# A change to a kernel

A Trainium2 kernel in raw Bass. Each change is traced through the code before it is run; then its result is given, and at the end why.

## The inputs

The reference program's inputs, by name, type and shape:

~~~text
L0_attn_x: float32 [4, 256, 256]
L0_attn_Wq: float32 [256, 2048]
L0_attn_bq: float32 [2048]
L0_attn_Wk: float32 [256, 2048]
L0_attn_bk: float32 [2048]
L0_attn_Wv: float32 [256, 2048]
L0_attn_bv: float32 [2048]
L0_attn_Wo: float32 [2048, 256]
L0_attn_bo: float32 [256]
L0_ffn_gate_w: float32 [8, 256]
L0_ffn_shared_wg: float32 [352, 256]
L0_ffn_shared_wu: float32 [352, 256]
L0_ffn_shared_wd: float32 [256, 352]
L0_ffn_exp_wg: float32 [8, 176, 256]
L0_ffn_exp_wu: float32 [8, 176, 256]
L0_ffn_exp_wd: float32 [8, 256, 176]
L1_attn_qkv_w: float32 [3072, 256]
L1_attn_qkv_b: float32 [3072]
L1_attn_out_w: float32 [256, 2048]
L1_attn_out_b: float32 [256]
L1_attn_sinks: float32 [32]
L1_ffn_gate_w: float32 [16, 256]
L1_ffn_gate_b: float32 [16]
L1_ffn_w1: float32 [16, 176, 256]
L1_ffn_b1: float32 [16, 176]
L1_ffn_w2: float32 [16, 256, 176]
L1_ffn_b2: float32 [16, 256]
L1_ffn_w3: float32 [16, 176, 256]
L1_ffn_b3: float32 [16, 176]
L1_ffn_ws1: float32 [352, 256]
L1_ffn_bs1: float32 [352]
L1_ffn_ws2: float32 [256, 352]
L1_ffn_bs2: float32 [256]
L1_ffn_ws3: float32 [352, 256]
L1_ffn_bs3: float32 [352]
~~~

## The kernel

This version passes the check below. Parts that the changes do not touch are left out, as marked.

~~~python
import math
from contextlib import ExitStack
import concourse.bass as bass
import numpy as np
from concourse import mybir
F32 = mybir.dt.float32
F32R = mybir.dt.float32r
BF16 = mybir.dt.bfloat16
ALU = mybir.AluOpType
ACT = mybir.ActivationFunctionType
AX = mybir.AxisListType
P = 128
B, T, D = 4, 256, 256
TOK = B * T
NT = TOK // P
KD = D // P
HALF = TOK // 2
# ... lines 18 to 20 left out
FF = 176
E = (8, 16)
TOPK = (2, 6)
NJ = tuple(-(-(e + 2) * FF // P) for e in E)
ROUTE_SCALE0 = 2.5
EPS = 1e-5
SCALE0 = 1.0 / math.sqrt(DH0)
MASKED = -1e30
PAD = -1e30
CHOSEN = 1e30
WQ, WKV, WOC, WFF, WQKV = 512, 1024, 1024, 896, 768
# ... lines 32 to 35 left out
N_Q0, N_KV0, N_OUT, N_QKV1 = 8, 8, 4, 8
AT_Q0 = 0
AT_KV0 = AT_Q0 + N_Q0
# ... lines 39 to 44 stand in the diff
    with ExitStack() as ctx:
        def sb(name, shape, dt=F32):
            return ctx.enter_context(nc.sbuf_tensor(name, shape, dt))
        sems = {}
        def sem(name):
            if name not in sems:
                sems[name] = ctx.enter_context(nc.semaphore(name))
            return sems[name]
        xres = sb("xres", [P, NT, D])
        xt_hi = sb("xt_hi", [P, KD, TOK], F32R)
        xt_lo = sb("xt_lo", [P, KD, TOK], F32R)
# ... lines 56 to 60 left out
        ident = sb("ident", [P, P])
        ident_r = sb("ident_r", [P, P], F32R)
        ident_b = sb("ident_b", [P, P], BF16)
        mask_b = sb("mask_b", [P, 2 * P], BF16)
        zeros_b = sb("zeros_b", [P, HALF], BF16)
        eps_c = sb("eps_c", [P, 1])
        warm = sb("warm", [P, 2])
        bq_c, bq_s, bk_c, bv_c = (sb(n, [P, H0]) for n in ("bq_c", "bq_s", "bk_c", "bv_c"))
        bo_c = sb("bo_c", [P, 2, KD])
        b1_c = [sb(f"b1_c{l}", [P, NJ[l]]) for l in (0, 1)]
        b3_c = [sb(f"b3_c{l}", [P, NJ[l]]) for l in (0, 1)]
        b2_f = sb("b2_f", [P, D])
        b2_hi = sb("b2_hi", [P, D], F32R)
        b2_st = sb("b2_st", [P, D], F32R)
        gate_f = sb("gate_f", [P, 2, KD * P])
        gate_hi = sb("gate_hi", [P, 2, KD * P], F32R)
        gate_lo = sb("gate_lo", [P, 2, KD * P], F32R)
        gate_b_c = sb("gate_b_c", [P, E[1]])
# ... lines 79 to 83 left out
        mv = sb("mv", [P, NT, 2])
        std = sb("std", [P, NT])
        rstd = sb("rstd", [P, NT])
        lg = sb("lg", [P, NT, E[1]])
        val = sb("val", [P, NT, E[1] + 8])
        rep = sb("rep", [P, NT, E[1] + 8])
        top8 = sb("top8", [P, NT, 8])
        red = sb("red", [P, 4, NT])
        prob = sb("prob", [P, NT, E[1]])
        cw = sb("cw", [P, NT, E[1]])
        cw_s = sb("cw_s", [P, NT, P], F32R)
# ... lines 95 to 100 left out
        vp = sb("vp", [P, NT, 3 * DH1])
# ... lines 102 to 107 left out
        kt1, qt1, prb2, pt2, qkb, ra, rb, qkr = group(
            kt1=([P, 2, TOK], F32), qt1=([P, 2, TOK], F32), prb2=([P, 2, 2, 3 * P], F32), pt2=([P, 2, 2, 3 * P], F32),
            qkb=([P, 2, QK1], F32), ra=([P, 2, QK1], F32), rb=([P, 2, QK1], F32), qkr=([P, 4, QKV1], F32))
        with nc.sbuf_tensor("xn", [P, NT, D], F32) as xn, nc.sbuf_tensor("lg_t", [P, TOK], F32) as lg_t, \
                nc.sbuf_tensor("s_t", [P, KD, TOK], F32) as s_t:
            o_hi, o_lo, mask_f = group(o_hi=([P, 2, TOK], F32R), o_lo=([P, 2, TOK], F32R), mask_f=([P, 2 * P], F32))
            sg, hf, hw, h_hi, h_lo = group(
                sg=([P, 2, HALF], F32), hf=([P, 2, HALF], F32), hw=([P, 2, HALF], F32),
# ... lines 116 to 126 stand in the diff
        def load_chunk(sp, src, n_static, n, slot, width):
            if n_static is None or n_static >= 2:
                sp.wait_ge(w_split, n - 1)
            sp.dma_start(raw[:, slot, 0:width], src).then_inc(w_in[slot], 16)
        def split_chunk(pool, n_static, n, pair, slot, width, hi_only=0):
            pool.wait_ge(w_in[slot], pair * 16 + 16)
            if n_static is None or n_static >= 2:
                wait_apart(pool, w_used, n - 1)
            nc.gpsimd.tensor_copy(w_hi[:, slot, 0:width], raw[:, slot, 0:width]).then_inc(w_half, 1)
            pool.wait_ge(w_half, n + 1)
            nc.gpsimd.tensor_tensor(w_lo[:, slot, 0:width - hi_only], raw[:, slot, 0:width - hi_only],
                                    w_hi[:, slot, 0:width - hi_only].bitcast(F32), ALU.subtract).then_inc(w_split, 1)
        def mm3(dst, l_hi, l_lo, r_hi, r_lo, start, stop):
            nc.tensor.matmul(dst, l_hi, r_hi, start=start, stop=False)
            nc.tensor.matmul(dst, l_hi, r_lo, start=False, stop=False)
            return nc.tensor.matmul(dst, l_lo, r_hi, start=False, stop=stop)
# ... lines 143 to 149 left out
        def proj_tok(dst, slot, col, width, t):
            for k in range(KD):
                c = col + k * width
                last = mm3(dst, xt_hi[:, k, t * P:(t + 1) * P], xt_lo[:, k, t * P:(t + 1) * P],
                           w_hi[:, slot, c:c + width], w_lo[:, slot, c:c + width], k == 0, k == KD - 1)
            return last
        def groups(eng, body):
            body(0, 0, first=True)
            with eng.Fori(0, N_KV0 // 2 - 1) as i:
                body(i * 2 + 1, 1)
                body(i * 2 + 2, 0)
            body(N_KV0 - 1, 1, last=True)
# ... lines 162 to 173 stand in the diff
                             (cos_c[:, 0, :], rope_cos[0]), (cos_c[:, 1, :], rope_cos[1]),
                             (sin_c[:, 0, :], rope_sin[0]), (sin_c[:, 1, :], rope_sin[1])):
                sp.dma_start(dst, src).then_inc(s_small, 16)
            def stream(src, at, first, pairs, width, odd=0):
                with sp.Fori(first, pairs) as i:
                    for slot in (0, 1):
                        load_chunk(sp, src[bass.ds(i * 2 + slot, 1)].rearrange("a p n -> (a p) n"),
# ... lines 181 to 189 left out
            sp.wait_ge(w_rest, 2)
            stream(wo[1], AT_OUT[1], 1, N_OUT // 2, WOC)
            stream(wff[1], AT_FF[1], 0, NJ[1] // 2, WFF, odd=NJ[1] % 2)
            for half in (0, 1):
                sp.wait_ge(sem("res1"), 2 * half + 2)
                sp.dma_start(out.rearrange("(t p) d -> p t d", p=P)[:, half * 4:half * 4 + 4, :],
                             xres[:, half * 4:half * 4 + 4, :]).then_inc(s_out, 16)
# ... lines 197 to 228 stand in the diff
            def split_high(n, pair, slot, width):
                pool.wait_ge(w_in[slot], pair * 16 + 16)
                wait_apart(pool, w_used, n - 1)
                nc.gpsimd.tensor_copy(w_hi[:, slot, 0:width], raw[:, slot, 0:width]).then_inc(w_half, 1)
            def split_low(n, slot, width):
# ... lines 234 to 239 stand in the diff
            def heads0(g, par, first=False, last=False):
# ... lines 241 to 294 left out
            def rope(g, t):
# ... lines 296 to 306 left out
                nc.gpsimd.tensor_tensor(qkr[:, t % 4, QK1:QKV1], ra[:, t % 2, M1 * DH1:QK1], rb[:, t % 2, M1 * DH1:QK1],
                                        ALU.add).then_inc(sem("roped"), 1)
# ... lines 309 to 324 left out
            nc.gpsimd.tensor_tensor(w_lo[:, 0, WQKV:WOC], raw[:, 0, WQKV:WOC],
                                    w_hi[:, 0, WQKV:WOC].bitcast(F32), ALU.subtract).then_inc(w_rest, 1)
            split_out(1)
# ... lines 328 to 335 stand in the diff
                        last = nc.tensor.transpose(ps[:, k + 2 * (t // 4), (t % 4) * P:(t % 4 + 1) * P],
# ... lines 337 to 354 stand in the diff
                pe.wait_ge(sem(f"normed{parts}"), U + 1)
                for hh in range(parts):
                    for c in range(3):
                        last = nc.tensor.transpose(ps[:, bank + hh, c * P:(c + 1) * P],
                                                   prb[parts][:, u % 2, hh, c * P:(c + 1) * P], ident[:])
                last.then_inc(sem(f"p_t{parts}"), 1)
            def out_projection(l):
                for bank in range(4):
                    nc.tensor.matmul(ps[:, bank, :], zeros_b[:, 0:P], zeros_b[:], start=True, stop=False)
                with pe.Fori(0, N_OUT // 2) as i:
                    for slot in (0, 1):
# ... lines 366 to 368 left out
                        for r in range(4):
# ... lines 370 to 376 left out
                            last.then_inc(sem(f"o_used{l}") if r < 3 else w_used, 1)
# ... lines 378 to 380 left out
            def experts(l):
# ... lines 382 to 387 left out
                pe.wait_ge(sem("b2"), 2)
# ... lines 389 to 407 left out
                def down(j, slot, half, st, stop=False):
# ... lines 409 to 415 left out
                    last.then_inc(w_used if half else sem(f"h_used{l}"), 1)
# ... lines 417 to 431 left out
            def gate_and_back(l):
                for half in (0, 1):
                    pe.wait_ge(sem(f"prod{l}"), 2 * half + 2)
                    for t in range(4):
                        for m in range(KD):
                            c = (half * 4 + t) * P
                            last = nc.tensor.transpose(ps[:, 4 + half * 2 + t // 2, (t % 2) * D + m * P:(t % 2) * D + (m + 1) * P],
# ... lines 439 to 455 stand in the diff
            def keys0(g, par, hh, half, n, first=False):
                if not first:
                    pe.wait_ge(sem("k0"), g * 4 + n)
                proj(ps[:, 6, :], par, hh * KD * P, P, P, half).then_inc(sem("k0_ps"), 1)
            def values0(g, par, n, first=False):
# ... lines 461 to 463 left out
                proj_tok(ps[:, 7, T:2 * T], par, 4 * P, T, 2 * n + 1).then_inc(sem("v0_ps") if n < 3 else w_used, 1)
# ... lines 465 to 489 left out
            def transposed0(g, v, first):
# ... lines 491 to 496 stand in the diff
            values0(0, 0, 0, first=True)
# ... lines 498 to 522 left out
            pe.wait_ge(sem("o_evac1"), N_KV0 * UNITS)
# ... lines 524 to 531 stand in the diff
                proj_tok(ps[:, 7, 0:QKV1], par, 0, QKV1, t).then_inc(sem("qkv1_ps") if t < NT - 1 else w_used, 1)
            def transposed_qk(g, b):
                pe.wait_ge(sem("roped"), g * 8 + (2 * b + 2))
                for t in (2 * b, 2 * b + 1):
                    for c in range(3):
                        at = (c % 2) * T + (t % 2) * P
                        last = nc.tensor.transpose(ps[:, 4 + c // 2, at:at + P], qkr[:, t % 4, c * P:(c + 1) * P], ident[:])
# ... lines 539 to 543 left out
                    pe.wait_ge(sem("kt1"), g * 8 + (2 * b + 2))
# ... lines 545 to 559 left out
                pe.wait_ge(sem("kt1"), g * 8 + 2 * qk_done)
                transposes_of(v, g * 8 + v, 2, 4)
            def heads_out1(g, v, first):
# ... lines 563 to 566 left out
                for hh in (0, 1):
                    c = slice(DH1 * (1 - hh), DH1 * (1 - hh) + P)
                    nc.tensor.matmul(ps[:, 6, 0:T], vp[:, 2 * b, c], pt2[:, v % 2, hh, 0:T], start=hh == 0, stop=False)
                    last = nc.tensor.matmul(ps[:, 6, P:T], vp[:, 2 * b + 1, c], pt2[:, v % 2, hh, T:3 * P],
# ... lines 571 to 580 stand in the diff
                        if not (first and v < 3):
# ... lines 582 to 603 left out
            experts(1)
            gate_and_back(1)
        @block.scalar
# ... lines 607 to 633 stand in the diff
                    act.wait_ge(sem(f"p_t{parts}"), g * 8 + (u - 1))
                for hh in range(parts):
                    bank = u % 2 if parts == 1 else (u % 2) * 2 + hh
                    for qt in (0, 1):
                        c = slice(0, P) if qt == 0 else slice(P, 3 * P)
                        last = nc.scalar.activation(prb[parts][:, u % 2, hh, c], ps[:, bank, c], ACT.Exp,
                                                    bias=negmax[:, u % 2, qt, hh:hh + 1], scale=1.0,
# ... lines 641 to 672 left out
            def experts(l):
                act.wait_ge(sem(f"cw_tp{l}"), 1)
                for half in (0, 1):
                    nc.scalar.activation(cw_t[:, half * HALF:(half + 1) * HALF], ps[:, 4 + half, :], ACT.Copy)\
                        .then_inc(sem(f"cw_t{l}"), 1)
                load_table(ACT.Silu)
                def silu(j, half, st):
                    if not (isinstance(st, int) and st < 2):
                        act.wait_ge(sem(f"gu{l}"), st - 1)
                    wait_apart(act, sem(f"g{l}"), st + 1)
                    nc.scalar.activation(sg[:, half, :], ps[:, 4 if half == 0 else 7, :], ACT.Silu,
                                         bias=b1_c[l][:, bass.ds(j, 1)], scale=1.0).then_inc(sem(f"silu{l}"), 1)
                def high(j, half, st):
                    act.wait_ge(sem(f"gw{l}"), st + 1)
                    if not (isinstance(st, int) and st < 2):
                        if half:
                            act.wait_ge(w_used, j + AT_FF[l])
                        else:
                            act.wait_ge(sem(f"h_used{l}"), j)
                    nc.scalar.activation(h_hi[:, half, :], hw[:, half, :], ACT.Copy).then_inc(sem(f"h_hi{l}"), 1)
                def four(i, first):
                    for k in range(4):
                        st = k if first else i * 4 + k
                        j = (0 if first else i * 2) + k // 2
                        silu(j, k % 2, st)
                        high(j, k % 2, st)
                four(0, True)
                steps = 2 * NJ[l]
                with act.Fori(1, steps // 4) as i:
                    four(i, False)
# ... lines 703 to 732 stand in the diff
                                     bias=bk_c[:, bass.ds((g + n // 4) * 2 + hh, 1)], scale=1.0).then_inc(sem("k0"), 1)
# ... lines 734 to 745 left out
            for v in (6, 7):
# ... lines 747 to 753 stand in the diff
                nc.scalar.activation(qt1[:, :, b * T:(b + 1) * T], ps[:, 4, :].rearrange("p (c t) -> p c t", c=2), ACT.Copy)\
                    .then_inc(sem("qt1"), 1)
            queries1(0, 0)
            def heads1(g, par, first=False, last=False):
                for v in range(UNITS):
                    if v % 2 and not (last and v == 7):
                        queries1(g + 1 if v == 7 else g, (v + 1) // 2 % 4)
# ... lines 761 to 766 stand in the diff
            out_projection(1)
            experts(1)
        @block.vector
        def _(dve):
            def heads(l, i, r):
                if l == 0:
                    return qo[:].rearrange("p (b h t) -> p b h t", b=B, t=T)[:, :, bass.ds(i * 8 + r, 1), :]\
# ... lines 774 to 867 stand in the diff
                dve.wait_ge(sem(f"scores{parts}"), U + 1)
                b0 = u % 2 if parts == 1 else (u % 2) * 2
                nc.vector.tensor_reduce(negmax[:, u % 2, 0, 0:parts], ps[:, b0:b0 + parts, 0:P], AX.X, ALU.max, negate=True)\
                    .then_inc(sem(f"negmax{parts}"), 1)
                last = nc.vector.tensor_reduce(negmax[:, u % 2, 1, 0:parts], ps[:, b0:b0 + parts, P:3 * P], AX.X, ALU.max,
# ... lines 873 to 879 left out
            def normalised(g, u, parts):
                U = g * 8 + u
                dve.wait_ge(sem(f"exp{parts}"), U + 1)
                src = rsum[:, u % 2, :, 0:parts]
                if parts == 2:
                    nc.vector.tensor_tensor(den[:, u % 2], rsum[:, u % 2], sink_e[:, u % 2], ALU.add).then_inc(sem("den2"), 1)
                    dve.wait_ge(sem("den2"), U + 1)
                    src = den[:, u % 2]
                nc.vector.reciprocal(rinv[:, u % 2, :, 0:parts], src).then_inc(sem(f"recip{parts}"), 1)
# ... lines 889 to 902 left out
            def experts(l):
                def step(j, half, st):
                    first = isinstance(st, int) and st < 2
                    dve.wait_ge(sem(f"silu{l}"), st + 1)
                    dve.wait_ge(sem(f"u{l}"), st + 1)
                    nc.vector.scalar_tensor_tensor(hf[:, half, :], ps[:, 5, :], b3_c[l][:, bass.ds(j, 1)], sg[:, half, :],
                                                   ALU.add, ALU.mult).then_inc(sem(f"gu{l}"), 1)
                    dve.wait_ge(sem(f"gu{l}"), st + 1)
                    dve.wait_ge(sem(f"wr{l}"), st + 1)
                    if not first:
                        dve.wait_ge(sem(f"h_hi{l}"), st - 1)
                    nc.vector.tensor_tensor(hw[:, half, :], ps[:, 6, :], hf[:, half, :], ALU.mult).then_inc(sem(f"gw{l}"), 1)
                    dve.wait_ge(sem(f"h_hi{l}"), st + 1)
                    nc.vector.tensor_tensor(h_lo[:, half, :], hw[:, half, :], h_hi[:, half, :].bitcast(F32), ALU.subtract)\
                        .then_inc(sem(f"h_lo{l}"), 1)
                def four(i, first):
                    for k in range(4):
                        step((0 if first else i * 2) + k // 2, k % 2, k if first else i * 4 + k)
                four(0, True)
                steps = 2 * NJ[l]
                with dve.Fori(1, steps // 4) as i:
                    four(i, False)
                for st in range(steps // 4 * 4, steps):
                    step(st // 2, st % 2, st)
                for half in (0, 1):
                    for m in range(KD):
                        dve.wait_ge(sem(f"gate{l}"), 2 * half + m + 1)
                        h = slice(half * HALF, (half + 1) * HALF)
                        nc.vector.tensor_tensor(s_t[:, m, h], s_t[:, m, h],
                                                xn[:, half * 4 + m * 2:half * 4 + m * 2 + 2, :].rearrange("p a b -> p (a b)"),
                                                ALU.mult).then_inc(sem(f"prod{l}"), 1)
                for n in range(4):
# ... lines 935 to 950 stand in the diff
                    else:
                        dve.wait_ge(sem("q0_ps1"), i * 2 + (c // 2 + 1))
                    nc.vector.tensor_scalar(q_view[:, HALF:TOK, bass.ds(i * 4 + c, 1)].rearrange("p t c -> p (t c)"),
# ... lines 954 to 959 stand in the diff
                else:
                    dve.wait_ge(w_used, g + (AT_KV0 + 1))
                nc.vector.tensor_copy(v0[:, 2 * n:2 * n + 2, :].rearrange("p a b -> p (a b)"), ps[:, 7, :]).then_inc(sem("v0"), 1)
            def results0(g, v):
# ... lines 964 to 966 left out
                nc.vector.tensor_scalar(qo[:, bass.ds(g_of * 2 * T + (b * H0 * T + hh * T), T)], ps[:, 4 + v % 2, 0:T],
                                        bv_c[:, bass.ds(g_of * 2 + hh, 1)], None, ALU.add).then_inc(sem("o_evac1"), 1)
# ... lines 969 to 981 left out
            normalised(N_KV0 - 1, 7, 1)
# ... lines 983 to 993 stand in the diff
                    dve.wait_ge(sem("qkv1_ps"), g * 7 + (t + 1))
                else:
                    dve.wait_ge(w_used, g + (AT_QKV1 + 1))
                if not (isinstance(g, int) and g == 0 and t < 2):
                    dve.wait_ge(sem("roped"), N - 1)
                bias = bqkv_c[:, bass.ds(g * QKV1, QKV1)]
                nc.vector.tensor_tensor(qkb[:, t % 2, :], ps[:, 7, 0:QK1], bias[:, 0:QK1], ALU.add).then_inc(sem("qkb"), 1)
# ... lines 1001 to 1003 left out
                nc.vector.tensor_tensor(ra[:, t % 2, :], qkb[:, t % 2, :], cos_c[:, t % 2, :], ALU.mult).then_inc(sem("rope_cos"), 1)
# ... lines 1005 to 1008 left out
                    nc.vector.tensor_copy(kt1[rows, a, b * T:(b + 1) * T], ps[rows, 5, 0:T]).then_inc(sem("kt1"), 1)
# ... lines 1010 to 1018 left out
            def heads1(g, par, first=False, last=False):
                for v in range(UNITS):
# ... lines 1021 to 1026 left out
                        results1(g, v - 3)
                    if v < 4:
# ... lines 1029 to 1034 stand in the diff
                results1(N_QKV1 - 1, v)
            out_projection(1)
            experts(1)
# ... lines 1038 to 1093 left out
    gates = np.zeros((2, KD, P, P), np.float32)
# ... lines 1095 to 1132 left out
~~~

## The check

Each version is built for the chip and then run in the instruction-level simulator with its race detector on. The run must end, and the outputs must be finite and agree with the reference within bounds. A version can fail by a data race, a semaphore race, a deadlock, NaN or inf, wrong values, a read of memory that it has not written, or a refusal by the build. The simulator fills memory that was never written with NaN and refuses most reads of bytes that still belong to an earlier tile.

## Change 1, to the kernel above

~~~diff
--- before.py
+++ after.py
@@ -39,6 +39,7 @@
 AT_OUT = (AT_KV0 + N_KV0, AT_KV0 + N_KV0 + N_OUT + NJ[0] + N_QKV1)
 AT_FF = (AT_OUT[0] + N_OUT, AT_OUT[1] + N_OUT)
 AT_QKV1 = AT_FF[0] + NJ[0]
+LOGITS = (4, 0)
 assert all(n % 2 == 0 for n in (AT_KV0, *AT_OUT, *AT_FF, AT_QKV1))
 def program(nc, x, wq0, wkv0, bq0, bk0, bv0, wo, bo, wff, b1, b3, b2, gates, gate_b,
             wqkv1, bqkv1, sinks, rope_cos, rope_sin, out):
@@ -116,11 +117,12 @@
                 h_hi=([P, 2, HALF], F32R), h_lo=([P, 2, HALF], F32R))
         prb, pt = {1: prb1, 2: prb2}, {1: pt1, 2: pt2}
         ps = ctx.enter_context(nc.psum_tensor("ps", [P, 8, 512], F32))
-        s_x, s_small, s_out = sem("x_in"), sem("small_in"), sem("out_written")
+        s_x, s_out = sem("x_in"), sem("out_written")
+        s_first, s_small = sem("first_small_in"), sem("small_in")
         w_in = [sem("w_in0"), sem("w_in1")]
         w_half, w_split, w_used = sem("w_half"), sem("w_split"), sem("w_used")
         w_rest = sem("w_rest")
-        NSMALL = 18
+        NFIRST, NSMALL = 4, 14
         def wait_apart(eng, semaphore, value):
             eng.wait_ge(semaphore, value)
             eng.sem_inc(sem("waits_apart"), 1)
@@ -162,12 +164,16 @@
         block = ctx.enter_context(nc.Block())
         @block.sync
         def _(sp):
-            sp.dma_start(xres[:, :, :], x.rearrange("(t p) d -> p t d", p=P)).then_inc(s_x, 16)
+            x_tiles = x.rearrange("(t p) d -> p t d", p=P)
+            sp.dma_start(xres[:, 0:4, :], x_tiles[:, 0:4, :]).then_inc(s_x, 16)
             load_chunk(sp, wq0[0], 0, 0, 0, WQ)
+            sp.wait_ge(s_x, 16)
+            sp.dma_start(xres[:, 4:8, :], x_tiles[:, 4:8, :]).then_inc(s_x, 16)
+            for dst, src in ((bq_c[:], bq0), (gate_f[:, 0, :], gates[0]), (gate_f[:, 1, :], gates[1]), (b2_f[:], b2)):
+                sp.dma_start(dst, src).then_inc(s_first, 16)
             load_chunk(sp, wq0[1], 1, 1, 1, WQ)
-            for dst, src in ((bq_c[:], bq0), (bk_c[:], bk0), (bv_c[:], bv0), (bo_c[:], bo),
+            for dst, src in ((bk_c[:], bk0), (bv_c[:], bv0), (bo_c[:], bo),
                              (b1_c[0][:], b1[0]), (b1_c[1][:], b1[1]), (b3_c[0][:], b3[0]), (b3_c[1][:], b3[1]),
-                             (b2_f[:], b2), (gate_f[:, 0, :], gates[0]), (gate_f[:, 1, :], gates[1]),
                              (gate_b_c[:], gate_b.to_broadcast([P, E[1]])),
                              (bqkv_c[:], bqkv1.to_broadcast([P, G1 * QKV1])),
                              (sinks_c[:], sinks.to_broadcast([P, G1 * M1])),
@@ -197,32 +203,31 @@
             sp.wait_ge(s_out, 32)
         @block.gpsimd
         def _(pool):
-            consts = sem("consts")
-            nc.gpsimd.memset(ident[:], 0.0).then_inc(consts, 1)
-            nc.gpsimd.memset(mask_f[:], 0.0).then_inc(consts, 1)
-            nc.gpsimd.memset(eps_c[:], EPS).then_inc(consts, 1)
-            pool.wait_ge(consts, 3)
+            masks = sem("masks")
+            nc.gpsimd.memset(ident[:], 0.0).then_inc(sem("ident"), 1)
+            nc.gpsimd.memset(eps_c[:], EPS).then_inc(sem("eps"), 1)
+            pool.wait_ge(sem("ident"), 1)
             nc.gpsimd.affine_select(out=ident[:], in_=ident[:], compare_op=ALU.not_equal, fill=1.0,
-                                    base=0, pattern=[[-1, P]], channel_multiplier=1).then_inc(consts, 1)
+                                    base=0, pattern=[[-1, P]], channel_multiplier=1).then_inc(sem("ident"), 1)
+            split_chunk(pool, 0, 0, 0, 0, WQ)
+            pool.wait_ge(s_first, 16 * NFIRST)
+            nc.gpsimd.tensor_scalar(bq_s[:], bq_c[:], SCALE0, None, ALU.mult).then_inc(sem("bq_s"), 1)
+            nc.gpsimd.tensor_copy(gate_hi[:], gate_f[:]).then_inc(sem("gates"), 1)
+            pool.wait_ge(sem("gates"), 1)
+            nc.gpsimd.tensor_tensor(gate_lo[:], gate_f[:], gate_hi[:].bitcast(F32), ALU.subtract).then_inc(sem("gates"), 1)
+            split_chunk(pool, 1, 1, 0, 1, WQ)
+            nc.gpsimd.memset(mask_f[:], 0.0).then_inc(masks, 1)
+            pool.wait_ge(masks, 1)
             nc.gpsimd.affine_select(out=mask_f[:, 0:P], in_=mask_f[:, 0:P], compare_op=ALU.is_gt, fill=MASKED,
-                                    base=0, pattern=[[1, P]], channel_multiplier=-1).then_inc(consts, 1)
+                                    base=0, pattern=[[1, P]], channel_multiplier=-1).then_inc(masks, 1)
             nc.gpsimd.affine_select(out=mask_f[:, P:2 * P], in_=mask_f[:, P:2 * P], compare_op=ALU.is_ge, fill=MASKED,
-                                    base=0, pattern=[[-1, P]], channel_multiplier=1).then_inc(consts, 1)
-            pool.wait_ge(consts, 6)
-            nc.gpsimd.tensor_copy(ident_r[:], ident[:]).then_inc(consts, 1)
-            nc.gpsimd.tensor_copy(ident_b[:], ident[:]).then_inc(consts, 1)
-            nc.gpsimd.tensor_copy(mask_b[:], mask_f[:]).then_inc(consts, 1)
-            nc.gpsimd.memset(zeros_b[:], 0.0).then_inc(consts, 1)
-            nc.gpsimd.memset(cw_s[:].bitcast(F32), 0.0).then_inc(consts, 1)
-            nc.gpsimd.memset(vp[:], 0.0).then_inc(consts, 1)
-            split_chunk(pool, 0, 0, 0, 0, WQ)
-            split_chunk(pool, 1, 1, 0, 1, WQ)
-            pool.wait_ge(s_small, 16 * NSMALL)
-            nc.gpsimd.tensor_copy(gate_hi[:], gate_f[:]).then_inc(consts, 1)
-            nc.gpsimd.tensor_copy(b2_hi[:], b2_f[:]).then_inc(consts, 1)
-            pool.wait_ge(consts, 14)
-            nc.gpsimd.tensor_tensor(gate_lo[:], gate_f[:], gate_hi[:].bitcast(F32), ALU.subtract).then_inc(consts, 1)
-            nc.gpsimd.tensor_scalar(bq_s[:], bq_c[:], SCALE0, None, ALU.mult).then_inc(consts, 1)
+                                    base=0, pattern=[[-1, P]], channel_multiplier=1).then_inc(masks, 1)
+            pool.wait_ge(masks, 3)
+            nc.gpsimd.tensor_copy(mask_b[:], mask_f[:]).then_inc(sem("consts"), 1)
+            nc.gpsimd.tensor_copy(ident_r[:], ident[:]).then_inc(sem("consts"), 1)
+            nc.gpsimd.tensor_copy(ident_b[:], ident[:]).then_inc(sem("consts"), 1)
+            nc.gpsimd.memset(zeros_b[:], 0.0).then_inc(sem("consts"), 1)
+            nc.gpsimd.memset(vp[:], 0.0).then_inc(sem("consts"), 1)
             with pool.Fori(1, N_Q0 // 2) as i:
                 for slot in (0, 1):
                     split_chunk(pool, None, i * 2 + slot, i, slot, WQ)
@@ -234,6 +239,8 @@
                 pool.wait_ge(w_half, n + 1)
                 nc.gpsimd.tensor_tensor(w_lo[:, slot, 0:width], raw[:, slot, 0:width],
                                         w_hi[:, slot, 0:width].bitcast(F32), ALU.subtract).then_inc(w_split, 1)
+            nc.gpsimd.tensor_copy(b2_hi[:], b2_f[:]).then_inc(sem("consts"), 1)
+            pool.wait_ge(s_small, 16 * NSMALL)
             split_chunk(pool, None, AT_KV0, AT_KV0 // 2, 0, WKV)
             pool.wait_ge(sem("q0_evac_act"), N_Q0 * 2)
             pool.wait_ge(sem("q0_evac_dve"), N_Q0 * 2)
@@ -328,8 +335,7 @@
             split_experts(1)
         @block.tensor
         def _(pe):
-            def norm_and_logits(l):
-                pe.wait_ge(sem("consts"), 16)
+            def transpose_norm(l):
                 for t in range(NT):
                     pe.wait_ge(sem(f"xn{l}"), t + 1)
                     for k in range(KD):
@@ -337,18 +343,18 @@
                                                    xn[:, t, k * P:(k + 1) * P], ident[:])
                     if t % 4 == 3:
                         last.then_inc(sem(f"xn_t{l}"), 1)
-                for half in (0, 1):
-                    pe.wait_ge(sem(f"xt{l}"), 2 * half + 2)
-                    for k in range(KD):
-                        g = slice(k * P, (k + 1) * P)
-                        r = slice(half * HALF, (half + 1) * HALF)
-                        last = mm3(ps[:, 4 + half, :], gate_hi[:, l, g], gate_lo[:, l, g],
-                                   xt_hi[:, k, r], xt_lo[:, k, r], k == 0, k == KD - 1)
-                    last.then_inc(sem(f"lg{l}"), 1)
+            def logits(l, half):
+                for k in range(KD):
+                    g = slice(k * P, (k + 1) * P)
+                    r = slice(half * HALF, (half + 1) * HALF)
+                    last = mm3(ps[:, LOGITS[l] + half, :], gate_hi[:, l, g], gate_lo[:, l, g],
+                               xt_hi[:, k, r], xt_lo[:, k, r], k == 0, k == KD - 1)
+                last.then_inc(sem(f"lg{l}"), 1)
+            def logits_back(l):
                 for half in (0, 1):
                     pe.wait_ge(sem(f"lg_t{l}"), half + 1)
                     for t in range(4):
-                        last = nc.tensor.transpose(ps[:, 6 + half, t * P:(t + 1) * P],
+                        last = nc.tensor.transpose(ps[:, LOGITS[l] + 2 + half, t * P:(t + 1) * P],
                                                    lg_t[:, (half * 4 + t) * P:(half * 4 + t + 1) * P], ident[:])
                     last.then_inc(sem(f"lg_tok{l}"), 1)
             def transposes_of(u, U, parts, bank):
@@ -439,17 +445,25 @@
                                                        s_t[:, m, c:c + P], ident[:])
                         if t % 2:
                             last.then_inc(sem(f"prod_t{l}"), 1)
-            norm_and_logits(0)
+            pe.wait_ge(sem("ident"), 2)
+            transpose_norm(0)
             def queries(i, first):
                 for slot in (0, 1):
                     pe.wait_ge(w_split, i * 2 + (slot + 1))
                     for cc in (0, 1):
                         for half in (0, 1):
+                            if first and slot == 0 and cc == 0:
+                                pe.wait_ge(sem("xt0"), 2 * half + 2)
                             if not (first and slot == 0):
                                 pe.wait_ge(sem("q0_evac_act" if half == 0 else "q0_evac_dve"), i * 4 + (slot * 2 + cc - 1))
                             last = proj(ps[:, cc * 2 + half, :], slot, cc * 2 * P, P, P, half)
                             last.then_inc(w_used if (cc, half) == (1, 1) else sem(f"q0_ps{half}"), 1)
-            pe.wait_ge(sem("xt0"), 4)
+                        if first and (slot, cc) == (0, 0):
+                            pe.wait_ge(sem("gates"), 2)
+                            logits(0, 0)
+                            logits(0, 1)
+                        if first and (slot, cc) == (0, 1):
+                            logits_back(0)
             queries(0, True)
             with pe.Fori(1, N_Q0 // 2) as i:
                 queries(i, False)
@@ -491,6 +505,7 @@
                 if not (first and v < 2):
                     pe.wait_ge(sem("pt1"), g * 8 + (v - 1))
                 transposes_of(v, g * 8 + v, 1, 2 + v % 2)
+            pe.wait_ge(sem("consts"), 6)
             pe.wait_ge(w_split, AT_KV0 + 1)
             keys0(0, 0, 0, 0, 0, first=True)
             keys0(0, 0, 1, 0, 1)
@@ -524,8 +539,7 @@
             out_projection(0)
             experts(0)
             gate_and_back(0)
-            norm_and_logits(1)
-            pe.wait_ge(sem("xt1"), 4)
+            transpose_norm(1)
             def projected1(g, par, t, first=False):
                 if not first:
                     pe.wait_ge(sem("qkv1"), g * 8 + t)
@@ -571,10 +585,17 @@
                                             start=False, stop=hh == 1)
                 last.then_inc(sem("o_ps2"), 1)
             pe.wait_ge(w_split, AT_QKV1 + 1)
-            pe.wait_ge(sem("shifted"), 1)
+            pe.wait_ge(sem("xt1"), 2)
             for t in range(4):
                 projected1(0, 0, t, first=t == 0)
+                if t < 2:
+                    if t == 0:
+                        pe.wait_ge(sem("xt1"), 4)
+                    logits(1, t)
+                if t == 2:
+                    logits_back(1)
             transposed_qk(0, 0)
+            pe.wait_ge(sem("lg"), 2)
             def heads1(g, par, first=False, last=False):
                 for v in range(UNITS):
                     if v % 2 and not (last and v == 7):
@@ -607,27 +628,27 @@
         def _(act):
             def load_table(func):
                 nc.scalar.activation(warm[:, 1:2], warm[:, 0:1], func)
-            def norm_and_logits(l):
-                act.wait_ge(sem(f"mv{l}"), NT)
-                nc.scalar.activation(std[:], mv[:, :, 1], ACT.Sqrt, bias=eps_c[:], scale=1.0).then_inc(sem(f"std{l}"), 1)
+            def norm(l):
+                for half in (0, 1):
+                    act.wait_ge(sem(f"mv{l}"), 4 * half + 4)
+                    t = slice(4 * half, 4 * half + 4)
+                    nc.scalar.activation(std[:, t], mv[:, t, 1], ACT.Sqrt, bias=eps_c[:], scale=1.0).then_inc(sem(f"std{l}"), 1)
                 for half in (0, 1):
                     act.wait_ge(sem(f"xn_t{l}"), half + 1)
                     for k in range(KD):
                         nc.scalar.activation(xt_hi[:, k, half * HALF:(half + 1) * HALF], ps[:, k + 2 * half, :], ACT.Copy)\
                             .then_inc(sem(f"xt_hi{l}"), 1)
+            def logits_out(l):
                 for half in (0, 1):
                     act.wait_ge(sem(f"lg{l}"), half + 1)
-                    nc.scalar.activation(lg_t[:, half * HALF:(half + 1) * HALF], ps[:, 4 + half, :], ACT.Copy)\
+                    nc.scalar.activation(lg_t[:, half * HALF:(half + 1) * HALF], ps[:, LOGITS[l] + half, :], ACT.Copy)\
                         .then_inc(sem(f"lg_t{l}"), 1)
-                if l == 0:
-                    act.wait_ge(sem("lg_tok0"), 2)
-                    for half in (0, 1):
-                        nc.scalar.activation(prob[:, half * 4:half * 4 + 4, 0:E[0]],
-                                             ps[:, 6 + half, :].rearrange("p (t c) -> p t c", c=P)[:, :, 0:E[0]],
-                                             ACT.Sigmoid).then_inc(sem("prob0"), 1)
-                else:
-                    act.wait_ge(sem("shifted"), 1)
-                    nc.scalar.activation(prob[:], lg[:], ACT.Exp).then_inc(sem("prob1"), 1)
+            def token_logits(l, dst, func, done):
+                act.wait_ge(sem(f"lg_tok{l}"), 2)
+                for half in (0, 1):
+                    nc.scalar.activation(dst[:, half * 4:half * 4 + 4, 0:E[l]],
+                                         ps[:, LOGITS[l] + 2 + half, :].rearrange("p (t c) -> p t c", c=P)[:, :, 0:E[l]],
+                                         func).then_inc(done, 1)
             def exps(g, u, parts, first):
                 act.wait_ge(sem(f"max{parts}"), g * 8 + (u + 1))
                 if not (first and u < 2):
@@ -703,30 +724,44 @@
                 for st in range(steps // 4 * 4, steps):
                     silu(st // 2, st % 2, st)
                     high(st // 2, st % 2, st)
-                act.wait_ge(w_used, AT_FF[l] + NJ[l])
                 for half in (0, 1):
+                    if half == 0:
+                        act.wait_ge(sem(f"h_used{l}"), NJ[l])
+                    else:
+                        act.wait_ge(w_used, AT_FF[l] + NJ[l])
                     for m in range(KD):
                         nc.scalar.activation(xn[:, half * 4 + m * 2:half * 4 + m * 2 + 2, :].rearrange("p a b -> p (a b)"),
                                              ps[:, m + 2 * half, :], ACT.Silu).then_inc(sem(f"gate{l}"), 1)
+                if l == 0:
+                    load_table(ACT.Sqrt)
             def heads(l, i, r):
                 if l == 0:
                     return qo[:].rearrange("p (b h t) -> p b h t", b=B, t=T)[:, :, bass.ds(i * 8 + r, 1), :]\
                         .rearrange("p b h t -> p b (h t)")
                 return qo[:].rearrange("p (g n) -> p g n", n=TOK)[:, bass.ds(i * 8 + r, 1), :]\
                     .rearrange("p g (b t) -> p (g b) t", b=B)
-            act.wait_ge(sem("consts"), 16)
+            act.wait_ge(sem("eps"), 1)
             nc.scalar.activation(warm[:, 0:1], eps_c[:], ACT.Copy).then_inc(sem("warm"), 1)
             act.wait_ge(sem("warm"), 1)
-            act.wait_ge(s_small, 16 * NSMALL)
-            norm_and_logits(0)
+            load_table(ACT.Sqrt)
+            norm(0)
             q_view = qo[:].rearrange("p (t c) -> p t c", c=H0)
-            load_table(ACT.Exp)
-            with act.Fori(0, N_Q0 // 2) as i:
+            def queries(i):
                 for c in range(4):
                     act.wait_ge(sem("q0_ps0"), i * 4 + (c + 1))
                     nc.scalar.activation(q_view[:, 0:HALF, bass.ds(i * 4 + c, 1)].rearrange("p t c -> p (t c)"), ps[:, (c % 2) * 2, :],
                                          ACT.Identity, bias=bq_s[:, bass.ds(i * 4 + c, 1)], scale=SCALE0)\
                         .then_inc(sem("q0_evac_act"), 1)
+                    if isinstance(i, int) and c == 0:
+                        logits_out(0)
+                    if isinstance(i, int) and c == 1:
+                        token_logits(0, prob, ACT.Sigmoid, sem("prob0"))
+            act.wait_ge(sem("bq_s"), 1)
+            queries(0)
+            load_table(ACT.Exp)
+            act.wait_ge(s_small, 16 * NSMALL)
+            with act.Fori(1, N_Q0 // 2) as i:
+                queries(i)
             def keys0(g, hh, half, n):
                 wait_apart(act, sem("k0_ps"), g * 4 + (n + 1))
                 nc.scalar.activation(kt0[:, hh, half * HALF:(half + 1) * HALF], ps[:, 6, :], ACT.Identity,
@@ -747,7 +782,9 @@
                 evac_transposed(N_KV0 - 1, v, 1, 2 + v % 2, False)
             out_projection(0)
             experts(0)
-            norm_and_logits(1)
+            norm(1)
+            logits_out(1)
+            token_logits(1, lg, ACT.Copy, sem("lg"))
             load_table(ACT.Exp)
             def queries1(g, b):
                 act.wait_ge(sem("qk_t"), g * 4 + (b + 1))
@@ -761,6 +798,9 @@
                     if not (first and v < 2):
                         evac_transposed(g, v - 2, 2, 4, first)
                     exps(g, v, 2, first)
+                    if last and v == 4:
+                        act.wait_ge(sem("shifted"), 1)
+                        nc.scalar.activation(prob[:], lg[:], ACT.Exp).then_inc(sem("prob1"), 1)
             groups(act, heads1)
             for v in (6, 7):
                 evac_transposed(N_QKV1 - 1, v, 2, 4, False)
@@ -774,94 +814,95 @@
                         .rearrange("p b h t -> p b (h t)")
                 return qo[:].rearrange("p (g n) -> p g n", n=TOK)[:, bass.ds(i * 8 + r, 1), :]\
                     .rearrange("p g (b t) -> p (g b) t", b=B)
-            def norm(l):
-                for t in range(NT):
+            def norm_stats(l, half):
+                for t in range(half * 4, half * 4 + 4):
                     if l == 1 and t % 2 == 0:
                         dve.wait_ge(sem("res0"), t // 2 + 1)
                     nc.vector.bn_stats(stats[:, t, :], xres[:, t, :]).then_inc(sem(f"stats{l}"), 1)
-                for t in range(NT):
+                for t in range(half * 4, half * 4 + 4):
                     dve.wait_ge(sem(f"stats{l}"), t + 1)
                     nc.vector.bn_aggr(mv[:, t, :], stats[:, t, :]).then_inc(sem(f"mv{l}"), 1)
-                dve.wait_ge(sem(f"std{l}"), 1)
-                nc.vector.reciprocal(rstd[:], std[:]).then_inc(sem(f"rstd{l}"), 1)
-                dve.wait_ge(sem(f"rstd{l}"), 1)
-                for t in range(NT):
+            def norm_apply(l, half):
+                h = slice(half * 4, half * 4 + 4)
+                dve.wait_ge(sem(f"std{l}"), half + 1)
+                nc.vector.reciprocal(rstd[:, h], std[:, h]).then_inc(sem(f"rstd{l}"), 1)
+                dve.wait_ge(sem(f"rstd{l}"), half + 1)
+                for t in range(half * 4, half * 4 + 4):
                     nc.vector.tensor_scalar(xn[:, t, :], xres[:, t, :], mv[:, t, 0:1], rstd[:, t:t + 1],
                                             ALU.subtract, ALU.mult).then_inc(sem(f"xn{l}"), 1)
-                for half in (0, 1):
-                    for k in range(KD):
-                        h = slice(half * HALF, (half + 1) * HALF)
-                        dve.wait_ge(sem(f"xt_hi{l}"), 2 * half + k + 1)
-                        nc.vector.tensor_tensor(xt_lo[:, k, h], ps[:, k + 2 * half, :], xt_hi[:, k, h].bitcast(F32),
-                                                ALU.subtract).then_inc(sem(f"xt{l}"), 1)
-            def route(l):
+            def norm_low(l, half):
+                for k in range(KD):
+                    h = slice(half * HALF, (half + 1) * HALF)
+                    dve.wait_ge(sem(f"xt_hi{l}"), 2 * half + k + 1)
+                    nc.vector.tensor_tensor(xt_lo[:, k, h], ps[:, k + 2 * half, :], xt_hi[:, k, h].bitcast(F32),
+                                            ALU.subtract).then_inc(sem(f"xt{l}"), 1)
+            routed = {0: 0, 1: 0}
+            def step(l, ins):
+                routed[l] += 1
+                ins.then_inc(sem(f"route{l}"), 1)
+            def settle(l):
+                dve.wait_ge(sem(f"route{l}"), routed[l])
+            def shift_logits():
+                dve.wait_ge(sem("lg"), 2)
+                step(1, nc.vector.tensor_reduce(red[:, 0, :], lg[:], AX.X, ALU.max))
+                settle(1)
+                nc.vector.tensor_tensor(lg[:], lg[:], red[:, 0, :].unsqueeze(2).to_broadcast([P, NT, E[1]]),
+                                        ALU.subtract).then_inc(sem("shifted"), 1)
+            def scores_of(l):
                 e = E[l]
-                chain = sem(f"route{l}")
-                n = [0]
-                def step(ins):
-                    n[0] += 1
-                    ins.then_inc(chain, 1)
-                def settle():
-                    dve.wait_ge(chain, n[0])
                 sc = prob[:, :, 0:e]
+                step(l, nc.vector.memset(val[:, :, e:e + 8], PAD))
                 if l == 1:
-                    dve.wait_ge(sem("lg_tok1"), 2)
-                    for half in (0, 1):
-                        src = ps[:, 6 + half, :].rearrange("p (t c) -> p t c", c=P)[:, :, 0:e]
-                        step(nc.vector.tensor_copy(lg[:, half * 4:half * 4 + 4, :], src))
-                    settle()
-                    step(nc.vector.tensor_reduce(red[:, 0, :], lg[:], AX.X, ALU.max))
-                    settle()
-                    nc.vector.tensor_tensor(lg[:], lg[:], red[:, 0, :].unsqueeze(2).to_broadcast([P, NT, e]),
-                                            ALU.subtract).then_inc(sem("shifted"), 1)
                     dve.wait_ge(sem("prob1"), 1)
-                    step(nc.vector.tensor_reduce(red[:, 1, :], sc, AX.X, ALU.add))
-                    settle()
-                    step(nc.vector.reciprocal(red[:, 2, :], red[:, 1, :]))
-                    settle()
-                    step(nc.vector.tensor_tensor(sc, sc, red[:, 2, :].unsqueeze(2).to_broadcast([P, NT, e]), ALU.mult))
-                    settle()
-                    step(nc.vector.tensor_tensor(val[:, :, 0:e], sc, gate_b_c[:].unsqueeze(1).to_broadcast([P, NT, e]), ALU.add))
+                    step(l, nc.vector.tensor_reduce(red[:, 1, :], sc, AX.X, ALU.add))
+                    settle(l)
+                    step(l, nc.vector.reciprocal(red[:, 2, :], red[:, 1, :]))
+                    settle(l)
+                    step(l, nc.vector.tensor_tensor(sc, sc, red[:, 2, :].unsqueeze(2).to_broadcast([P, NT, e]), ALU.mult))
+                    settle(l)
+                    step(l, nc.vector.tensor_tensor(val[:, :, 0:e], sc, gate_b_c[:].unsqueeze(1).to_broadcast([P, NT, e]), ALU.add))
                 else:
                     dve.wait_ge(sem("prob0"), 2)
-                    step(nc.vector.tensor_copy(val[:, :, 0:e], sc))
-                step(nc.vector.memset(val[:, :, e:e + 8], PAD))
-                settle()
+                    step(l, nc.vector.tensor_copy(val[:, :, 0:e], sc))
+            def choose(l):
+                e = E[l]
+                settle(l)
                 for t in range(NT):
-                    step(nc.vector.max(top8[:, t, :], val[:, t, 0:e + 8]))
-                settle()
-                step(nc.vector.memset(top8[:, :, TOPK[l]:8], PAD))
-                settle()
+                    step(l, nc.vector.max(top8[:, t, :], val[:, t, 0:e + 8]))
+                settle(l)
+                step(l, nc.vector.memset(top8[:, :, TOPK[l]:8], PAD))
+                settle(l)
                 for t in range(NT):
-                    step(nc.vector.match_replace(rep[:, t, 0:e + 8], top8[:, t, :], val[:, t, 0:e + 8], CHOSEN))
-                settle()
-                step(nc.vector.tensor_scalar(cw[:, :, 0:e], rep[:, :, 0:e], CHOSEN, None, ALU.is_equal))
-                settle()
-                step(nc.vector.tensor_tensor(cw[:, :, 0:e], cw[:, :, 0:e], sc, ALU.mult))
-                settle()
+                    step(l, nc.vector.match_replace(rep[:, t, 0:e + 8], top8[:, t, :], val[:, t, 0:e + 8], CHOSEN))
+            def weigh(l):
+                e = E[l]
+                sc = prob[:, :, 0:e]
+                step(l, nc.vector.memset(cw_s[:].bitcast(F32), 0.0))
+                settle(l)
+                step(l, nc.vector.tensor_scalar(cw[:, :, 0:e], rep[:, :, 0:e], CHOSEN, None, ALU.is_equal))
+                settle(l)
+                step(l, nc.vector.tensor_tensor(cw[:, :, 0:e], cw[:, :, 0:e], sc, ALU.mult))
+                settle(l)
                 if l == 0:
-                    step(nc.vector.tensor_reduce(red[:, 0, :], cw[:, :, 0:e], AX.X, ALU.add))
-                    settle()
-                    step(nc.vector.tensor_scalar(red[:, 1, :], red[:, 0, :], 1e-20, None, ALU.add))
-                    settle()
-                    step(nc.vector.reciprocal(red[:, 2, :], red[:, 1, :]))
-                    settle()
-                    step(nc.vector.tensor_tensor(cw[:, :, 0:e], cw[:, :, 0:e],
-                                                 red[:, 2, :].unsqueeze(2).to_broadcast([P, NT, e]), ALU.mult))
-                    settle()
-                    step(nc.vector.tensor_scalar(cw[:, :, 0:e], cw[:, :, 0:e], ROUTE_SCALE0, None, ALU.mult))
-                    settle()
-                else:
-                    step(nc.vector.memset(cw_s[:, :, 0:P].bitcast(F32), 0.0))
-                    settle()
+                    step(l, nc.vector.tensor_reduce(red[:, 0, :], cw[:, :, 0:e], AX.X, ALU.add))
+                    settle(l)
+                    step(l, nc.vector.tensor_scalar(red[:, 1, :], red[:, 0, :], 1e-20, None, ALU.add))
+                    settle(l)
+                    step(l, nc.vector.reciprocal(red[:, 2, :], red[:, 1, :]))
+                    settle(l)
+                    step(l, nc.vector.tensor_tensor(cw[:, :, 0:e], cw[:, :, 0:e],
+                                                    red[:, 2, :].unsqueeze(2).to_broadcast([P, NT, e]), ALU.mult))
+                    settle(l)
+                    step(l, nc.vector.tensor_scalar(cw[:, :, 0:e], cw[:, :, 0:e], ROUTE_SCALE0, None, ALU.mult))
+                    settle(l)
                 for q in (0, 2):
-                    step(nc.vector.tensor_copy(cw_s[:, :, 32 * q:32 * q + e], cw[:, :, 0:e]))
-                    step(nc.vector.memset(cw_s[:, :, 32 * q + e:32 * q + e + 1].bitcast(F32), 1.0))
-                settle()
+                    step(l, nc.vector.tensor_copy(cw_s[:, :, 32 * q:32 * q + e], cw[:, :, 0:e]))
+                    step(l, nc.vector.memset(cw_s[:, :, 32 * q + e:32 * q + e + 1].bitcast(F32), 1.0))
+                settle(l)
                 for q in (1, 3):
-                    step(nc.vector.tensor_tensor(cw_s[:, :, 32 * q:32 * q + e], cw[:, :, 0:e],
-                                                 cw_s[:, :, 0:e].bitcast(F32), ALU.subtract))
-                settle()
+                    step(l, nc.vector.tensor_tensor(cw_s[:, :, 32 * q:32 * q + e], cw[:, :, 0:e],
+                                                    cw_s[:, :, 0:e].bitcast(F32), ALU.subtract))
+                settle(l)
                 nc.vector.memset(red[:, 3, 0:1], 0.0).then_inc(sem(f"cw{l}"), 1)
             def maxima(g, u, parts, first):
                 U = g * 8 + u
@@ -935,16 +976,16 @@
                     dve.wait_ge(sem(f"prod_t{l}"), n + 1)
                     xv = xres[:, 2 * n:2 * n + 2, :].rearrange("p a b -> p (a b)")
                     nc.vector.tensor_tensor(xv, xv, ps[:, 4 + n, :], ALU.add).then_inc(sem(f"res{l}"), 1)
-            dve.wait_ge(s_x, 16)
-            norm(0)
-            dve.wait_ge(sem("consts"), 16)
-            dve.wait_ge(s_small, 16 * NSMALL)
-            nc.vector.tensor_copy(b2_st[0:64, :], b2_f[0:64, :]).then_inc(sem("b2"), 1)
-            nc.vector.tensor_tensor(b2_st[64:P, :], b2_f[64:P, :], b2_hi[64:P, :].bitcast(F32), ALU.subtract)\
-                .then_inc(sem("b2"), 1)
-            route(0)
+                    if l == 0 and n % 2:
+                        norm_stats(1, n // 2)
+            for half in (0, 1):
+                dve.wait_ge(s_x, 16 * half + 16)
+                norm_stats(0, half)
+                norm_apply(0, half)
+            for half in (0, 1):
+                norm_low(0, half)
             q_view = qo[:].rearrange("p (t c) -> p t c", c=H0)
-            with dve.Fori(0, N_Q0 // 2) as i:
+            def queries(i):
                 for c in range(4):
                     if c % 2:
                         dve.wait_ge(w_used, i * 2 + (AT_Q0 + c // 2 + 1))
@@ -954,6 +995,17 @@
                                             ps[:, (c % 2) * 2 + 1, :], bq_c[:, bass.ds(i * 4 + c, 1)], SCALE0, ALU.add,
                                             ALU.mult)\
                         .then_inc(sem("q0_evac_dve"), 1)
+                    if isinstance(i, int) and c:
+                        (scores_of, choose, weigh)[c - 1](0)
+            dve.wait_ge(s_first, 16 * NFIRST)
+            queries(0)
+            with dve.Fori(1, N_Q0 // 2) as i:
+                queries(i)
+            dve.wait_ge(s_small, 16 * NSMALL)
+            dve.wait_ge(sem("consts"), 6)
+            nc.vector.tensor_copy(b2_st[0:64, :], b2_f[0:64, :]).then_inc(sem("b2"), 1)
+            nc.vector.tensor_tensor(b2_st[64:P, :], b2_f[64:P, :], b2_hi[64:P, :].bitcast(F32), ALU.subtract)\
+                .then_inc(sem("b2"), 1)
             def values0(g, n):
                 if n < 3:
                     dve.wait_ge(sem("v0_ps"), g * 3 + (n + 1))
@@ -983,11 +1035,13 @@
             for v in (5, 6, 7):
                 results0(N_KV0 - 1, v)
             out_projection(0)
-            experts(0)
-            norm(1)
-            route(1)
             nc.vector.memset(kt1[64:P, 0, :], 0.0)
             nc.vector.memset(kt1[0:64, 1, :], 0.0)
+            experts(0)
+            for half in (0, 1):
+                norm_apply(1, half)
+            for half in (0, 1):
+                norm_low(1, half)
             def tile1(g, t):
                 N = g * 8 + t
                 if t < NT - 1:
@@ -1029,6 +1083,10 @@
                         tile1(g, v + 4)
                     elif not last:
                         tile1(g + 1, v - 4)
+                    elif v == 4:
+                        shift_logits()
+                    else:
+                        (scores_of, choose, weigh)[v - 5](1)
             groups(dve, heads1)
             normalised(N_QKV1 - 1, 7, 2)
             for v in (5, 6, 7):
~~~

### Trace

1. Hunks in diff order.
   - New `LOGITS = (4, 0)`.
   - `s_first` is split from `s_small`, with counts 4 and 14.
   - The x load becomes two DMAs, and the small loads are reordered.
   - Pool: `consts` is split into `ident`, `eps`, `gates`, `bq_s`, `masks` and `consts`. The `cw_s` memset moves to DVE and `b2_hi` moves after the query splits.
   - PE: `norm_and_logits` is split into `transpose_norm`, `logits` and `logits_back`, interleaved with queries and with `projected1`.
   - ACT: `norm` goes by halves; `logits_out` and `token_logits` are new; the gate waits change; `prob1` moves to the last `heads1`.
   - DVE: norm goes by halves and routing in stages; `norm_stats(1)` moves inside the residual loop; the two `kt1` memsets move before `experts(0)`.

2. DMA counts. `s_small` carries bk, bv, bo, two b1, two b3, gate_b, bqkv, sinks, two cos and two sin, which is 14. `s_first` carries bq, two gates and b2, which is 4. Could `dve.wait_ge(s_x, 16)` be met by a mixture of the two x loads? `sp.wait_ge(s_x, 16)` stands before the second one, so 16 means the first half landed. The Trainium skill (DMA: Bandwidth & Descriptors) says only the full count shows that the data landed, and each wait asks for a full count.

3. Pool semaphores. `ident`: the memset gives 1, the wait is 1, the select gives 2, and PE waits for 2. `gates`: the copy gives 1, `gate_lo` gives 2, and PE waits for 2. `masks` reaches 3 before `mask_b`. `consts`: mask_b, ident_r, ident_b, zeros_b and vp make 5, and `b2_hi` makes 6; PE and DVE wait for 6. `b2_hi` reads `b2_f` after Pool's own `s_first` wait. `bq_s` is awaited by ACT and `bq_c` (through `s_first`) by DVE. These close.

4. Layer 0 norm. DVE half 0 raises `mv0` to 4; ACT writes `std[:, 0:4]`; `std0`=1 releases `norm_apply(0,0)`. Half 1 uses 8 and 2. PE transposes into banks 0-3.
   - The query at bank 0 waits `xt0`>=2 (banks 0 and 1 read); bank 1 waits 4, by which banks 2 and 3 are read too.
   - Logits go to banks 4 and 5, and the transposes back to 6 and 7.
   - Does `keys0` or `values0` overwrite banks 6 and 7 before `token_logits` reads them? PE's later query trips need `q0_evac_act` counts that ACT raises only after `token_logits` (it follows c=1). That orders them.

5. Deadlock in the first query trip. ACT c=0 evacuates, then waits `lg0`, which PE issues right after cc=0. ACT c=1 then waits `lg_tok0`, issued after cc=1. DVE stops in `scores_of(0)` after c=1 until `prob0`=2. PE slot 1, cc=0 needs evacuation counts of 1, already given. No cycle. `weigh(0)` clears `cw_s` and settles before writing it, so the moved memset is covered.

6. Layer 0 tail. The ACT gate for half 0 waits `h_used0`>=NJ and reads banks 0 and 1; half 1 waits `w_used` and reads 2 and 3. `last.then_inc(w_used if half else sem(f"h_used{l}"), 1)` matches one count per j. The body of `down` is left out; the pairing agrees with `high`. `norm_stats(1, 0)` runs after n=1, when `res0`=2, and needs 1 and 2. The second call needs 3 and 4. It closes.

7. Layer 1 logits. PE waits `xt1`>=2, puts tile 0 in bank 7, then waits 4 and writes banks 0 and 1, already drained by `norm_low`. `logits_back(1)` fills 2 and 3. `pe.wait_ge(sem("lg"), 2)` stands before the heads reuse 0-3. ACT reads them all before `lg` is 2. Routing: at last v=4 DVE raises `shifted` and ACT raises `prob1` after its v=4 exp; DVE v=5 waits on it. The static `routed` counts hold because those calls happen once. No cycle.

8. The moved `kt1` memsets. `nc.vector.memset(kt1[64:P, 0, :], 0.0)` and the one for rows 0:64 of slice 1 now precede `experts(0)`. Who else writes those bytes before PE reads `kt1`? The body of `group` is left out, but space bears on it. Always live per partition: `qo` 16×1024×4 = 64 KiB, xres/xt 24, raw/w_hi/w_lo about 24, bqkv about 12, vp 6, cw_s 4, gates 6, others some 19; roughly 159 KiB.
   - The `kt1` group is about 41 KiB (8+8+6+6+qkb, ra, rb, qkr).
   - `xn`, `lg_t`, `s_t` are 20, and the o or h group 16.5 to 20.
   - Side by side that is far beyond the 208 KiB usable that the Trainium skill (SBUF page) gives. So the groups share bytes with the `with` block; they evidently allocate and release.

9. Where does `xn` lie relative to `kt1`? `kt1` is first in its group, [P,2,1024] fp32 = 8192 bytes. `xn` is first in the `with` allocated after that group, [P,8,256] fp32 = 8192 bytes. With scoped allocation both begin at the same base: `xn` lies over `kt1` exactly, `lg_t` over the front of `qt1`. The former place of the memsets fits this: after `route(1)`, which waited `lg_tok1`, hence after PE's last `xn` read.

10. Following the bytes. DVE zeroes the halves, then `experts(0)` has ACT write all of `xn` with the gate Silu, then `norm_apply(1, half)` writes all eight tiles of `xn` on 128 partitions. Nothing zeroes afterwards. `kt1[rows, a, ...]` copies fill only the row half for each a, so rows 64:128 of slice 0 and 0:64 of slice 1 would hold normalised activations.

11. Is it caught first as a race? The memset precedes DVE's later `h_lo0` increments, which reach ACT's gate through PE and `h_used0`; `norm_apply` follows on DVE's own queue behind DVE's waits in `experts(0)` for its own later `gu0` increments, and PE reads after `kt1` increments. The accesses are ordered, only in the wrong order. The bytes are written and finite, so neither NaN nor a never-written read follows. The layer 1 key halves would no longer cancel, and the scores take in a second head's products against stale `xn`.

12. Forecast. Counts, PSUM banks and waits elsewhere close. The one fault is the zeroing ahead of `xn` writes that share the bytes; it rests on the unseen `group`, supported by the space sum. It would occur on every schedule and give finite wrong layer 1 attention.

Verdict before the run: it gives wrong values (chance of passing: 27 in 100).

### Result

The version read memory that it had not written, or went out of bounds.

~~~text
RuntimeError: Attempt to read data for sbuf tensor kt1 (id: 65) accessed memory that's potentially conflicting with
  - xn (line 112, 
~~~

## Trying a fix

Steps 9 and 10 found this: `kt1` (id 65) shares bytes with `xn`, written after the zeroing. The message, cut after `xn (line 112, `, reports the read as a conflict with `xn`. The memsets must follow the last access to `xn` before the `kt1` reads; after `norm_low(1, 1)` that holds.

~~~diff
--- before.py
+++ after.py
@@ -1036,6 +1036,4 @@
                 results0(N_KV0 - 1, v)
             out_projection(0)
-            nc.vector.memset(kt1[64:P, 0, :], 0.0)
-            nc.vector.memset(kt1[0:64, 1, :], 0.0)
             experts(0)
             for half in (0, 1):
@@ -1043,4 +1041,6 @@
             for half in (0, 1):
                 norm_low(1, half)
+            nc.vector.memset(kt1[64:P, 0, :], 0.0)
+            nc.vector.memset(kt1[0:64, 1, :], 0.0)
             def tile1(g, t):
                 N = g * 8 + t
~~~

The last `norm_low` waits for `xt_hi1` to reach 4, which follows both `xn_t1` increments and so every PE read of `xn`. The zeroing then precedes the `kt1` copies on the same queue. No count changes. `lg_t` is still read later, so an overlap of it with `kt1` would fail, but the sizes in step 9 put it beside `qt1`. A second fault in the unseen bodies is the remaining risk; passing is likely. Chance of passing: 80 in 100.

The patched version passed the check.

The run confirms that zeroing after `norm_low` passes the check; it was not run on a chip. The patch cures the fault. It gives up one small part of the change, the zeroing ahead of `experts(0)`. The forecast's "beside `qt1`" misreports step 9, which put `lg_t` "over the front of `qt1`". Where `group` places its tiles was a guess at left-out lines; the pass does not prove that layout.

## Why change 1 failed

The rule is stated in the check above: the simulator refuses most reads of bytes that still belong to an earlier tile. Before the change the zeroing stood after `norm(1)` and `route(1)`, so no write of `xn` came between it and the reads of `kt1`. A chip would likely be harmed too: where `xn` lies over them, the halves that need to be zero would hold normalised activations, giving finite wrong scores (not run).

The trace in hindsight. Steps 8 to 10 reached the real lines and the real order. One size in step 8 is slightly off: `o_hi`, `o_lo` and `mask_f` take 8 + 8 + 1 = 17 KiB per partition, not 16.5, which changes nothing in its conclusion. Step 11 stopped short: "The bytes are written and finite, so neither NaN nor a never-written read follows." It considered only a never-written read and dropped the other half of the stated rule, the refusal of a read of another tile's bytes. Step 10 had just concluded that `xn` was the last writer of half of `kt1`. Putting the two together gives the refusal: the run stops at the read, so wrong values cannot be the first failure.

Step 9 also claimed that `xn` lies over `kt1` exactly, from an assumed allocation order; the message does not show the exact placement, and the pass of the patched version does not settle the layout. Step 12 rightly said that the overlap rests on the unseen `group`. Its forecast of finite wrong attention, and the verdict of wrong values, rest on the omission in step 11.

To carry over. When an initialising write to a buffer that shares bytes with another is moved earlier, check that no write to the other buffer falls between it and the reads; this simulator refuses most such reads as another tile's data before values are compared.
